# A change to a kernel

A Trainium2 kernel in raw Bass. Each change is traced through the code before it is run; then its result is given, and at the end why.

## The inputs

From the reference program:

~~~python
kernel_name = 'mk_prb_d1_jaxref_r8_616b84'
~~~

The reference program's inputs, by name, type and shape:

~~~text
L0_attn_x: float32 [4, 512, 128]
L0_attn_w_qkv: float32 [384, 128]
L0_attn_w_proj: float32 [128, 128]
L0_attn_b_proj: float32 [128]
L0_attn_rel_bias_table: float32 [32, 16]
L0_ffn_q_nw: float32 [255, 128]
L0_ffn_q_nb: float32 [255]
L0_ffn_q_w1: float32 [256, 128, 16]
L0_ffn_q_b1: float32 [256, 16]
L0_ffn_q_w2: float32 [256, 16, 128]
L0_ffn_q_b2: float32 [256, 128]
L0_ffn_k_nw: float32 [255, 128]
L0_ffn_k_nb: float32 [255]
L0_ffn_k_w1: float32 [256, 128, 16]
L0_ffn_k_b1: float32 [256, 16]
L0_ffn_k_w2: float32 [256, 16, 128]
L0_ffn_k_b2: float32 [256, 128]
L0_ffn_v_nw: float32 [255, 128]
L0_ffn_v_nb: float32 [255]
L0_ffn_v_w1: float32 [256, 128, 16]
L0_ffn_v_b1: float32 [256, 16]
L0_ffn_v_w2: float32 [256, 16, 128]
L0_ffn_v_b2: float32 [256, 128]
L0_ffn_f_nw: float32 [255, 128]
L0_ffn_f_nb: float32 [255]
L0_ffn_f_w1: float32 [256, 128, 16]
L0_ffn_f_b1: float32 [256, 16]
L0_ffn_f_w2: float32 [256, 16, 128]
L0_ffn_f_b2: float32 [256, 128]
~~~

## The kernel

This version passes the check below. Parts that the changes do not touch are left out, as marked.

~~~python
from contextlib import ExitStack
import concourse.bass as bass
from concourse import mybir
F32 = mybir.dt.float32
F32R = mybir.dt.float32r
BF16 = mybir.dt.bfloat16
I32 = mybir.dt.int32
ALU = mybir.AluOpType
ACT = mybir.ActivationFunctionType
X = mybir.AxisListType.X
P = 128
NB, NS = 4, 512
KT = NS // P
NT = NB * KT
H, D = 16, 8
HG = 4
HR = P // HG
NG = H // HG
BUCKETS = 32
SAT = 96
WIN = P + 2 * SAT
STRIP = 2 * NS - P
LEAVES, LW, NODES = 256, 16, 256
LB = P // LW
BLK = LEAVES // LB
TILES = NT + BLK
GT = 4
GROUPS = TILES // GT
GPS = GROUPS // NG
NTREE = 3
TF = 3
ROW = P + 4
WROW = 2 * P + 1
U = HG * KT
LAG = 6
SLOTS = U + LAG
STAGE_AT = [1, 2, 4, 6, 8, 9, 11, 13, 15, 16, 18, 20]
EPS_LN, EPS_SD = 1e-5, 1e-5
LOWEST = -3.0e38
C_ID, C_LQ, C_LK, C_HEAD, C_ONE, C_LEAF, C_B8, C_T, C_REV, C_N = 0, 128, 129, 130, 134, 138, 139, 171, 219, 347
CREDIT = {"ks": 1, "km": 1, "max": 2, "acc": 1, "osb": 1, "pv": 8, "p2": 17, "ot": 1, "pr": 1, "at": 1, "ex": 2,
          "yl": 1, "hh": 1, "hm": 1, "mk": 2, "yy": 1, "st": 16}
def window(kt):
    return max(0, P * kt - SAT), min(NS, P * kt + P + SAT)
def backward(a):
    (step, n), (one, cols) = a.ap
    return bass.AP(tensor=a.tensor, offset=a.offset + one * (cols - 1), ap=[[step, n], [-one, cols]])
def build(nc, x, wq, wk, wv, wp, bp, table, onehot, cf, cb, nw, nb, wl, b2, out):
    bias_hi = nc.dram_tensor("bias_hi", [H, 2 * NS], F32).ap()
    bias_lo = nc.dram_tensor("bias_lo", [H, 2 * NS], F32).ap()
    bias_bf = nc.dram_tensor("bias_bf", [H, 2 * NS], BF16).ap()
    xs = [nc.dram_tensor(f"xs{t}", [TILES * P, ROW], F32).ap() for t in range(NTREE)]
    ys = [nc.dram_tensor(f"ys{t}", [TILES * P, P], F32).ap() for t in range(NTREE)]
    ctx = ExitStack()
    with ctx:
        def sb(name, shape, dt=F32):
            return ctx.enter_context(nc.sbuf_tensor(name, shape, dt))
# ... lines 58 to 64 left out
        ks = sb("ks", [P, NS])
        pt = sb("pt", [P, 2, HG, NS])
        osb = sb("osb", [P, NS])
        v_all = sb("v_all", [P, NT, P])
        v_aug = sb("v_aug", [P, 2, KT, HG, HR])
        mx = sb("mx", [P, KT, P])
        att = sb("att", [P, KT, P])
        attT = sb("attT", [P, NS])
        acc = sb("acc", [P, NT, P])
# ... lines 74 to 82 left out
        xr = sb("xr", [P, NT, ROW])
        yt = sb("yt", [P, NTREE, NT, P])
# ... lines 85 to 88 left out
        hm = sb("hm", [P, GT, P])
        yl = sb("yl", [P, GT, P])
        low_s = sb("low_s", [P, 2, GT])
        slot = sb("slot", [P, NTREE + 1, NT], I32)
        leaf = sb("leaf", [P, NTREE + 1, NT], I32)
        ew = sb("ew", [P, (NTREE + 1) * TILES], I32)
        st = sb("st", [P, 8, NT])
        whole = sb("whole", [P, NT + BLK], I32)
        sm = sb("sm", [P, 5, TILES])
        flat = lambda a: a.rearrange("p a b -> p (a b)")
        t1, t2, t3 = flat(pt[:, 0]), flat(pt[:, 1]), flat(yt[:, 0])
        xn2T = flat(yt[:, 1])
        end = strip[:].rearrange("p a b -> p (a b)").bitcast(F32)
        tok = lambda a: a.rearrange("p (t c) -> p t c", c=P)
        f_hi = km[0:H, 0, 0:2].rearrange("p a b -> p (a b)")
        f_lo = km[0:H, 0, 2:4].rearrange("p a b -> p (a b)")
        f_bf = attT[0:H, :].bitcast(BF16)
        bpb = att[:, 0, :]
        tab_s = osb[0:BUCKETS, 0:H]
        ps = ctx.enter_context(nc.psum_tensor("ps", [P, 8, NS], F32))
        OB, WA, WB, BB = 4, 5, 6, 7
        bank = lambda i: ps[:, i, :]
        S = {n: ctx.enter_context(nc.semaphore(n)) for n in (
            "d_x d_c d_w d_u d_b d_f d_z d_n d_sc z_mx "
            "tick rt_in rt_out ones ln_sub ln_sq ln_out xT_ps xT_sb tab_ps tab_sb v_ps v_sb lg bit oh5 rk rt id wsc "
            "proj p1 mt p2 pv ot at pr h ex osb ats vr qs ks km max qs2 rc norm acc "
            "ld0 ld1 st xT xTs hh hr mk hm yy yl low "
            "g_y g_b t_ps t_sb s_ps s_mx s_ex pT_ps pT_sb o_ps y_sb y_add dv d_out").split()}
        LD = [S["ld0"], S["ld1"]]
        block = ctx.enter_context(nc.Block())
        @block.sync
        def _(sp):
            for n, k in CREDIT.items():
                sp.sem_inc(S[n], k)
            sp.dma_start(acc[:], x.rearrange("b (t p) c -> p (b t) c", p=P)).then_inc(S["d_x"], 16)
            sp.dma_start(cst[:], cf).then_inc(S["d_c"], 16)
            sp.dma_start(cbt[:], cb).then_inc(S["d_c"], 16)
            for i, t in enumerate((xTs, hr)):
                sp.dma_start(flat(t[0:BUCKETS]), onehot[:, i * NS:(i + 1) * NS]).then_inc(S["d_f"], 16)
            sp.dma_start(tab_s, table).then_inc(S["d_f"], 16)
            sp.dma_start(bpb, bass.AP(tensor=bp.tensor, offset=0, ap=[[0, P], [1, P]])).then_inc(S["d_w"], 16)
            for dst, src in ((wv_s, wv), (wp_s, wp), (wq_s, wq), (wk_s, wk)):
                sp.dma_start(dst[:], src).then_inc(S["d_w"], 16)
            for i, bucket in enumerate((BUCKETS // 2 - 1, BUCKETS - 1)):
                sp.dma_start(far[:, i, :], bass.AP(tensor=table.tensor, offset=bucket * H, ap=[[0, P], [1, H]])
# ... lines 134 to 145 left out
            for dst, tab in ((u_hi, bias_hi), (u_lo, bias_lo)):
                sp.dma_start(dst[:].bitcast(F32), bass.AP(tensor=tab.tensor, offset=NS - P - SAT,
                                                          ap=[[1, P], [2 * NS, H], [1, WIN]])).then_inc(S["d_u"], 16)
            sp.dma_start(strip[:], bass.AP(tensor=bias_bf.tensor, offset=0,
                                           ap=[[1, P], [2 * NS, H], [1, STRIP]])).then_inc(S["d_u"], 16)
            sp.wait_ge(S["ln_out"], 2)
            sp.dma_start(t3[:, 0:3 * NODES].rearrange("p (a n) -> p a n", n=NODES), nw[:, 0:3, :]).then_inc(S["d_n"], 16)
            sp.dma_start(t3[:, 3 * NODES:6 * NODES].rearrange("p (a n) -> p a n", n=NODES),
                         bass.AP(tensor=nb.tensor, offset=0, ap=[[0, P], [NODES, 3], [1, NODES]])).then_inc(S["d_n"], 16)
            def load(t, m, par, n):
                for k in range(GT):
                    e = sp.value_load(ew[0:1, bass.ds(n * GT + k, 1)], min_val=0, max_val=4 * BLK - 1)
                    sp.dma_start(wt[:, par, k, :], wl[bass.ds(e, 1), :, :].rearrange("a p c -> p (a c)")).then_inc(LD[par], 16)
                sp.dma_start(xl[:, par], xs[t][bass.ds(m * GT * P, GT * P), :].rearrange("(t p) c -> p t c", p=P)
                             ).then_inc(LD[par], 16)
            def store(t, m, n):
                sp.wait_ge(S["yl"], n + 1 + CREDIT["yl"])
                sp.dma_start(ys[t][bass.ds(m * GT * P, GT * P), :].rearrange("(t p) c -> p t c", p=P), yl[:]
                             ).then_inc(S["st"], 16)
            def tree(t, n0, following):
                with sp.Fori(0, GROUPS // 2 - 1) as i:
                    for par in range(2):
                        m = i * 2 + par
                        store(t, m, m + n0)
                        load(t, m + 2, par, m + (n0 + 2))
                if following is not None:
                    sp.wait_ge(S["d_sc"], 16 * NT * (following + 1))
                for par in range(2):
                    store(t, GROUPS - 2 + par, n0 + GROUPS - 2 + par)
                    if following is not None:
                        load(following, par, par, n0 + GROUPS + par)
            sp.wait_ge(S["d_sc"], 16 * NT)
            load(0, 0, 0, 0)
            load(0, 1, 1, 1)
            for t in range(NTREE):
                tree(t, t * GROUPS, t + 1 if t + 1 < NTREE else None)
            sp.wait_ge(S["acc"], NB + CREDIT["acc"])
            sp.dma_start(end[:, 0:NODES], nw[:, TF, :]).then_inc(S["d_n"], 16)
            sp.dma_start(end[:, NODES:2 * NODES], bass.AP(tensor=nb.tensor, offset=TF * NODES, ap=[[0, P], [1, NODES]])
                         ).then_inc(S["d_n"], 16)
            sp.wait_ge(S["d_sc"], 16 * NT * (TF + 1))
            load(0, 0, 0, TF * GROUPS)
            load(0, 1, 1, TF * GROUPS + 1)
            tree(0, TF * GROUPS, None)
            sp.wait_ge(S["g_b"], 16 * NT * 4)
            sp.dma_start(out.rearrange("b (t p) c -> p (b t) c", p=P), acc[:]).then_inc(S["d_out"], 16)
            sp.wait_ge(S["d_out"], 16)
        @block.gpsimd
        def _(pool):
            pool.memset(flat(mx[:]), 0.0).then_inc(S["z_mx"], 1)
            pool.memset(xr[:, :, P:ROW], 0.0).then_inc(S["ones"], 1)
            pool.memset(v_aug[:].rearrange("p a b c d -> p (a b c d)"), 1.0).then_inc(S["ones"], 1)
            def scatter(t):
                pool.wait_ge(S["id"], max(t + 1, NTREE))
                for k in range(NT):
                    pool.indirect_dma_start(out=xs[t % TF][:, :], out_offset=bass.IndirectOffsetOnAxis(ap=slot[:, t, k:k + 1], axis=0),
                                            in_=xr[:, k, :], in_offset=None).then_inc(S["d_sc"], 16)
                pool.wait_ge(S["d_sc"], 16 * NT * (t + 1))
            def gather(t, dst, add):
                pool.wait_ge(S["st"], 16 * GROUPS * (t + 1) + CREDIT["st"])
                for src, idx, g, op in ((ys[t % TF], slot, "g_y", ALU.add if add else ALU.bypass), (b2, leaf, "g_b", ALU.add)):
                    for k in range(NT):
                        pool.indirect_dma_start(out=dst[:, k, :], out_offset=None, in_=src[:, :],
                                                in_offset=bass.IndirectOffsetOnAxis(ap=idx[:, t, k:k + 1], axis=0),
                                                compute_op=op).then_inc(S[g], 16)
                    pool.wait_ge(S[g], 16 * NT * (t + 1))
            pool.wait_ge(S["d_z"], 16 * NTREE)
            for t in range(NTREE):
                scatter(t)
            for t in range(NTREE):
                gather(t, yt[:, t], False)
            scatter(TF)
            pool.wait_ge(S["y_add"], 1)
            gather(TF, acc, True)
        @block.vector
        def _(dve):
            V = nc.vector
            count = [0]
            def then(ins):
                count[0] += 1
                ins.then_inc(S["dv"], 1)
                dve.wait_ge(S["dv"], count[0])
            col = lambda c, n=1: cst[:, c:c + n]
            lg_bank = lambda k: bank(k).rearrange("p (t n) -> p t n", n=NODES)
            def norm(src, dst, k, diff, sq):
                then(V.tensor_reduce(st[:, k, :], src, X, ALU.add))
                then(V.tensor_scalar(st[:, k, :], st[:, k, :], -1.0 / P, None, ALU.mult))
                V.tensor_tensor(diff, src, st[:, k, :].unsqueeze(2).to_broadcast([P, NT, P]), ALU.add).then_inc(S["ln_sub"], 1)
                dve.wait_ge(S["ln_sq"], k // 2 + 1)
                then(V.tensor_reduce(st[:, k + 1, :], sq, X, ALU.add))
            def inverse_root(k, nth):
                v, r, e = st[:, k, :], st[:, 6, :], st[:, 7, :]
                dve.wait_ge(S["rt_in"], nth)
                dve.wait_ge(S["rt_out"], nth)
                then(V.reciprocal(r, st[:, 5, :]))
                then(V.tensor_tensor(e, r, r, ALU.mult))
                then(V.tensor_tensor(e, e, v, ALU.mult))
                then(V.tensor_scalar(e, e, -0.5, 1.5, ALU.mult, ALU.add))
                then(V.tensor_tensor(v, r, e, ALU.mult))
            dve.wait_ge(S["d_x"], 16)
            norm(acc[:], None, 0, tok(t1), tok(t2))
            V.tensor_scalar(st[:, 1, :], st[:, 1, :], 1.0 / P, EPS_LN, ALU.mult, ALU.add).then_inc(S["rt_in"], 1)
            inverse_root(1, 1)
            V.tensor_tensor(tok(t1), tok(t1), st[:, 1, :].unsqueeze(2).to_broadcast([P, NT, P]), ALU.mult).then_inc(S["ln_out"], 1)
            dve.wait_ge(S["ln_out"], 1)
            norm(tok(t1), None, 2, tok(t3), tok(t2))
            V.tensor_scalar(st[:, 3, :], st[:, 3, :], 1.0 / (P - 1), None, ALU.mult).then_inc(S["rt_in"], 1)
            dve.wait_ge(S["rt_out"], 2)
            then(V.tensor_scalar(st[:, 6, :], st[:, 5, :], 1e-18, None, ALU.max))
            then(V.reciprocal(st[:, 6, :], st[:, 6, :]))
            then(V.tensor_tensor(st[:, 6, :], st[:, 6, :], st[:, 3, :], ALU.mult))
            then(V.tensor_tensor(st[:, 6, :], st[:, 6, :], st[:, 5, :], ALU.add))
            V.tensor_scalar(st[:, 3, :], st[:, 6, :], 0.5, EPS_SD, ALU.mult, ALU.add).then_inc(S["rt_in"], 1)
            inverse_root(3, 3)
            V.tensor_tensor(xr[:, :, 0:P], tok(t3), st[:, 3, :].unsqueeze(2).to_broadcast([P, NT, P]), ALU.mult).then_inc(S["ln_out"], 1)
            dve.wait_ge(S["tab_ps"], 1)
            rev = ps[0:H, WA:WA + 2, :]
# ... lines 263 to 268 left out
            dve.wait_ge(S["d_c"], 32)
            V.tensor_copy(rev_r[:], col(C_REV, P)).then_inc(S["wsc"], 1)
            V.tensor_scalar(wq_s[:], wq_s[:], float(D) ** -0.5, None, ALU.mult).then_inc(S["wsc"], 1)
            V.tensor_tensor(acc[:], acc[:], bpb.unsqueeze(1).to_broadcast([P, NT, P]), ALU.add).then_inc(S["wsc"], 1)
            dve.wait_ge(S["ones"], 2)
            def route(t, nbv, bits, work):
# ... lines 275 to 330 left out
                dve.sem_inc(S["id"], 1)
# ... lines 332 to 338 left out
            def split_q(n, par):
                dve.wait_ge(S["h"], 2 * n + 1)
                dve.wait_ge(S["p2"], U * n + 1)
                V.scalar_tensor_tensor(qs[:, par], hq[:].bitcast(F32), col(C_LQ), bank(WA), ALU.mult, ALU.add
                                       ).then_inc(S["qs"], 1)
            def split_k(n, par):
                dve.wait_ge(S["h"], 2 * n + 2)
                dve.wait_ge(S["km"], HG * n + 1)
                V.scalar_tensor_tensor(ks[:], hq[:].bitcast(F32), col(C_LK), bank(WA), ALU.mult, ALU.add
                                       ).then_inc(S["ks"], 1)
                dve.wait_ge(S["ks"], n + 1 + CREDIT["ks"])
                for j in range(HG):
                    V.tensor_scalar(km[:, par, j], ks[:], col(C_HEAD + j), col(C_ONE + j), ALU.mult, ALU.add
                                    ).then_inc(S["km"], 1)
            def row_max(n, g, u):
                qt, j = divmod(u, HG)
                dve.wait_ge(S["p1"], U * n + u + 1)
                dve.sem_inc(S["tick"], 1)
                b0 = P * qt
                V.tensor_tensor_reduce(out=bank(u % 2), in0=bank(u % 2), in1=strip[:, HG * g + j, b0:b0 + NS],
                                       scale=1.0, scalar=LOWEST, op0=ALU.add, op1=ALU.max,
                                       accum_out=mx[:, qt, HR * j + 24:HR * j + 25]).then_inc(S["max"], 1)
            def sub_max(n, par):
                dve.wait_ge(S["mt"], n + 1)
                V.tensor_tensor(qs[:, par], qs[:, par].bitcast(F32), bank(WB), ALU.subtract).then_inc(S["qs2"], 1)
            def normalise(n, b, g):
# ... lines 365 to 367 left out
                o = bank(WB).rearrange("p (t j r) -> p t j r", t=KT, r=HR)
                V.reciprocal(rc[:], o[:, :, :, D]).then_inc(S["rc"], 1)
                dve.wait_ge(S["rc"], n + 1)
                a = att[:, :, g * HG * D:(g + 1) * HG * D].rearrange("p t (j d) -> p t j d", d=D)
                V.tensor_tensor(a, o[:, :, :, 0:D], rc[:].unsqueeze(3).to_broadcast([P, KT, HG, D]), ALU.mult
                                ).then_inc(S["norm"], 1)
            def add_out(b):
                dve.wait_ge(S["pr"], b + 1 + CREDIT["pr"])
                a = acc[:, bass.ds(b * KT, KT), :]
                V.tensor_tensor(a, a, bank(WB).rearrange("p (t c) -> p t c", c=P), ALU.add).then_inc(S["acc"], 1)
            def stage(k, n, half, par, t):
                if k == 0:
                    dve.wait_ge(LD[par], half * (16 * (GT + 1)) + 16 * (GT + 1))
                    dve.wait_ge(S["mk"], n + 1)
                    V.tensor_scalar(low_s[:, par, :].unsqueeze(2), xl[:, par, :, bass.ds(t + P, 1)], 1.0, None, ALU.mult).then_inc(S["low"], 1)
                elif k == 2:
                    dve.wait_ge(S["mk"], n + 1 + CREDIT["mk"])
                    dve.wait_ge(S["hr"], n + 1)
                    dve.wait_ge(S["yy"], n + CREDIT["yy"])
                    V.scalar_tensor_tensor(flat(hm[:]), bank(BB), col(C_LEAF), flat(hr[:]), ALU.is_equal, ALU.mult
                                           ).then_inc(S["hm"], 1)
                elif k == 3:
                    dve.wait_ge(S["yy"], n + 1 + CREDIT["yy"])
                    dve.wait_ge(S["st"], 16 * n + CREDIT["st"])
                    V.tensor_copy(flat(yl[:]), bank(BB)).then_inc(S["yl"], 1)
            def step(b, g, nxt, tree):
                n = b * NG + g
                par = g % 2
                sub_max(n, par)
                if nxt:
                    split_q(n + 1, 1 - par)
                    split_k(n + 1, 1 - par)
                if g > 0:
                    normalise(n - 1, b, g - 1)
                for slot_ in range(SLOTS):
                    if slot_ >= LAG and nxt:
                        row_max(n + 1, nxt[1], slot_ - LAG)
                    if tree is not None and slot_ in STAGE_AT:
                        r, k = divmod(STAGE_AT.index(slot_), 4)
                        i = GPS * g + r
                        stage(k, tree * GROUPS + i, tree * (GROUPS // 2) + i // 2, i % 2, tree)
                if g == NG - 1:
                    normalise(n, b, g)
                    add_out(b)
            dve.wait_ge(S["d_u"], 48)
            split_q(0, 0)
            split_k(0, 0)
            dve.wait_ge(S["d_z"], 16 * NTREE)
            for u in range(U):
                row_max(0, 0, u)
            with dve.Fori(0, NTREE) as b:
                for g in range(NG):
                    step(b, g, (b, g + 1) if g + 1 < NG else (b + 1, 0), b)
            for g in range(NG):
                step(NB - 1, g, (NB - 1, g + 1) if g + 1 < NG else None, None)
            for i in range(NT):
                dve.wait_ge(S["s_ps"], i + 1)
                V.tensor_reduce(st[:, 6, i:i + 1], bank(i % 2), X, ALU.max, negate=True).then_inc(S["s_mx"], 1)
                dve.wait_ge(S["o_ps"], i + 1)
                then(V.reciprocal(st[:, 7, i:i + 1], st[:, 5, i:i + 1]))
                V.scalar_tensor_tensor(xr[:, i, 0:P], ps[:, OB, (i % KT) * P:(i % KT + 1) * P], st[:, 7, i:i + 1],
                                       xr[:, i, 0:P], ALU.mult, ALU.add).then_inc(S["y_sb"], 1)
            dve.wait_ge(S["y_sb"], NT)
            V.tensor_tensor(acc[:], acc[:], xr[:, :, 0:P], ALU.add).then_inc(S["y_add"], 1)
            dve.wait_ge(S["d_n"], 64)
            nbf = end[:, NODES:2 * NODES]
            then(V.tensor_scalar(nbf, nbf, -1.0, None, ALU.mult))
            bits_f = end[:, 1024:3072].bitcast(BF16).rearrange("p (t n) -> p t n", n=NODES)
            route(TF, nbf, bits_f, end[:, 3072:5120])
            with dve.Fori(0, GROUPS // 2) as i:
                for par in range(2):
                    for k in range(4):
                        n = i * 2 + (NTREE * GROUPS + par)
                        stage(k, n, i + NTREE * GROUPS // 2, par, 0)
        @block.scalar
        def _(act):
            A = nc.scalar
            def root(nth, k):
                act.wait_ge(S["rt_in"], nth)
                A.activation(st[:, 5, :], st[:, k, :], ACT.Sqrt).then_inc(S["rt_out"], 1)
            for k, (src, dst) in enumerate(((t1, t2), (t3, t2))):
                act.wait_ge(S["ln_sub"], k + 1)
                A.activation(dst, src, ACT.Square).then_inc(S["ln_sq"], 1)
                if k == 0:
                    root(1, 1)
                else:
                    root(2, 3)
                    root(3, 3)
            for k in range(4):
                act.wait_ge(S["xT_ps"], k + 1)
                A.activation(xnT[:, k * NS:(k + 1) * NS], bank(k), ACT.Copy).then_inc(S["xT_sb"], 1)
            for k in range(4):
                act.wait_ge(S["v_ps"], k + 1)
                A.activation(flat(v_all[:, 4 * k:4 * k + 4, :]), bank(k), ACT.Copy).then_inc(S["v_sb"], 1)
            for k in range(4):
                act.wait_ge(S["xT_ps"], 4 + k + 1)
                A.activation(xn2T[:, k * NS:(k + 1) * NS], bank(4 + k), ACT.Copy).then_inc(S["xT_sb"], 1)
            def high(n, which):
                act.wait_ge(S["proj"], 2 * n + which + 1)
                if which == 0:
                    act.wait_ge(S["ks"], n + CREDIT["ks"])
                else:
                    act.wait_ge(S["qs"], n + 1)
                A.activation(hq[:], bank(WA), ACT.Copy).then_inc(S["h"], 1)
            def values(n, b, g, par):
                act.wait_ge(S["pv"], KT * n + 4)
                A.activation(v_aug[:, par, :, :, 0:D],
                             v_all[:, bass.ds(b * KT, KT), g * HG * D:(g + 1) * HG * D].rearrange("p t (j d) -> p t j d", d=D),
                             ACT.Copy).then_inc(S["vr"], 1)
            def exps(n, g, u):
                kt, j = divmod(u, HG)
                act.wait_ge(S["p2"], U * n + u + 1 + CREDIT["p2"])
                act.wait_ge(S["pv"], KT * n + kt - 1 + CREDIT["pv"])
                lo, hi = window(kt)
                cuts = [(a, b_, c) for a, b_, c in ((0, lo, far[:, 1, HG * g + j:HG * g + j + 1]), (lo, hi, 0.0),
# ... lines 483 to 485 left out
                last.then_inc(S["ex"], 1)
            def stage(k, n, par, func):
                if k == 0:
                    act.wait_ge(S["xT"], n + 1)
                    act.wait_ge(S["hh"], n + CREDIT["hh"])
                    A.activation(flat(xTs[:]), bank(BB), ACT.Copy).then_inc(S["xTs"], 1)
                elif k == 1:
                    act.wait_ge(S["hh"], n + 1 + CREDIT["hh"])
                    act.wait_ge(S["hm"], n + CREDIT["hm"])
                    for i in range(GT):
                        last = A.activation(hr[:, i, :], ps[:, BB, i * P:(i + 1) * P], func, bias=wt[:, par, i, 2 * P:WROW])
                    last.then_inc(S["hr"], 1)
            def step(b, g, nxt, tree):
                n = b * NG + g
                if nxt:
                    high(n + 1, 0)
                for slot_ in range(SLOTS):
                    if slot_ < U:
                        exps(n, g, slot_)
                    if slot_ == 1 and nxt:
                        high(n + 1, 1)
                    if slot_ == 10 and nxt:
                        values(n + 1, nxt[0], nxt[1], (g + 1) % 2)
                    if tree is not None and slot_ in STAGE_AT:
                        r, k = divmod(STAGE_AT.index(slot_), 4)
                        i = GPS * g + r
                        stage(k, tree * GROUPS + i, i % 2, ACT.Relu)
                act.wait_ge(S["pv"], KT * n + KT + CREDIT["pv"])
                act.wait_ge(S["ot"], n + CREDIT["ot"])
                A.activation(osb[:], bank(OB), ACT.Copy).then_inc(S["osb"], 1)
                if g == NG - 1:
                    act.wait_ge(S["at"], b + 1 + CREDIT["at"])
                    act.wait_ge(S["pr"], b + CREDIT["pr"])
                    A.activation(attT[:], bank(WB), ACT.Copy).then_inc(S["ats"], 1)
            act.wait_ge(S["ones"], 2)
            high(0, 0)
            high(0, 1)
            values(0, 0, 0, 0)
            act.wait_ge(S["d_b"], 48)
            act.wait_ge(S["wsc"], 3)
            with act.Fori(0, NTREE) as b:
                for g in range(NG):
                    step(b, g, (b, g + 1) if g + 1 < NG else (b + 1, 0), b)
            for g in range(NG):
                step(NB - 1, g, (NB - 1, g + 1) if g + 1 < NG else None, None)
            for t in range(8):
                act.wait_ge(S["t_ps"], t + 1)
                A.activation(flat(pt[:, t % 2])[:, t // 2 * NS:(t // 2 + 1) * NS], bank(t % 8), ACT.Copy,
                             scale=float(P) ** -0.5 if t % 2 == 0 else 1.0).then_inc(S["t_sb"], 1)
            for i in range(NT):
                act.wait_ge(S["s_mx"], i + 1)
                if i >= 1:
                    act.wait_ge(S["pT_ps"], i)
                A.activation(ks[:], bank(i % 2), ACT.Exp, bias=st[:, 6, i:i + 1], accum_out=st[:, 5, i:i + 1]
                             ).then_inc(S["s_ex"], 1)
                act.wait_ge(S["pT_ps"], i + 1)
                if i >= 1:
                    act.wait_ge(S["o_ps"], i)
                A.activation(osb[:], bank(2 + i % 2), ACT.Copy).then_inc(S["pT_sb"], 1)
            for k in range(4):
                act.wait_ge(S["xT_ps"], 8 + k + 1)
                A.activation(xnT[:, k * NS:(k + 1) * NS], bank(4 + k), ACT.Copy).then_inc(S["xT_sb"], 1)
            with act.Fori(0, GROUPS // 2) as i:
                for par in range(2):
                    for k in range(4):
                        stage(k, i * 2 + (NTREE * GROUPS + par), par, ACT.Gelu)
        @block.tensor
        def _(pe):
            T = nc.tensor
            ident = cst[:, C_ID:C_ID + P]
            quarter = lambda b_, k: ps[:, b_, k * P:(k + 1) * P]
            pe.wait_ge(S["d_f"], 48)
            for i, t in enumerate((xTs, hr)):
                b_ = WA + i
                last = T.matmul(ps[0:H, b_, :], tab_s, flat(t[0:BUCKETS]), start=True, stop=True)
            last.then_inc(S["tab_ps"], 1)
            pe.wait_ge(S["tab_sb"], 3)
            pe.wait_ge(S["d_c"], 32)
            def transposes(src, b0, done):
                for k in range(4):
                    for i in range(4):
                        last = T.transpose(quarter(b0 + k, i), src(4 * k + i), ident)
                    last.then_inc(S[done], 1)
            pe.wait_ge(S["ln_out"], 1)
            transposes(lambda i: tok(t1)[:, i, :], 0, "xT_ps")
# ... lines 571 to 577 left out
            transposes(lambda i: xr[:, i, 0:P], 4, "xT_ps")
            def logits(t, src, w):
                for k in range(8):
                    for i in range(2):
                        last = T.matmul(ps[:, k, i * NODES:(i + 1) * NODES], src[:, (2 * k + i) * P:(2 * k + i + 1) * P], w,
                                        start=True, stop=True)
                    last.then_inc(S["lg"], 1)
            def ranks(t, work):
                wb = work.bitcast(BF16)
                o = wb[:, 30 * NT:62 * NT].rearrange("p (t n) -> p t n", n=BLK)
                tri, ones = cbt[:, 0], cbt[:, 1]
                pe.wait_ge(S["oh5"], t + 1)
                T.matmul(bank(0), tri, wb[:, 30 * NT:62 * NT], start=True, stop=False)
                for i in range(NT - 1):
                    T.matmul(ps[:, 0, (i + 1) * BLK:], ones, o[:, i:i + 1, :].to_broadcast([P, NT - 1 - i, BLK]),
                             start=False, stop=i == NT - 2)
                for i in range(NT):
                    last = T.matmul(ps[:, 1, 0:BLK], ones, o[:, i, :], start=i == 0, stop=i == NT - 1)
                last.then_inc(S["rk"], 1)
# ... lines 597 to 604 left out
            def project(n, b, g, which):
                if which == 0:
                    pe.wait_ge(S["ks"], n + CREDIT["ks"])
                else:
                    pe.wait_ge(S["qs"], n + 1)
                T.matmul(bank(WA), (wq_s, wk_s)[which][:, g, :], xnT[:, bass.ds(b * NS, NS)], start=True, stop=True
                         ).then_inc(S["proj"], 1)
            def scores_q(n, u, par):
                qt, j = divmod(u, HG)
                if u == 0:
                    pe.wait_ge(S["qs"], n + 1)
                if u < HG:
                    pe.wait_ge(S["km"], HG * n + j + 1 + CREDIT["km"])
                pe.wait_ge(S["max"], U * n + u - 1 + CREDIT["max"])
                T.matmul(bank(u % 2), qs[:, par, qt * P:(qt + 1) * P], backward(km[:, par, j, :]), start=True, stop=True
                         ).then_inc(S["p1"], 1)
# ... lines 621 to 669 left out
            def stage(k, n, half, par):
                if k == 0:
                    pe.wait_ge(LD[par], half * (16 * (GT + 1)) + 16 * (GT + 1))
                    pe.wait_ge(S["yl"], n + CREDIT["yl"])
                    for i in range(GT):
                        last = T.transpose(quarter(BB, i), xl[:, par, i, 0:P], ident)
                    last.then_inc(S["xT"], 1)
                elif k == 1:
                    pe.wait_ge(S["xTs"], n + 1)
                    for i in range(GT):
                        last = T.matmul(quarter(BB, i), wt[:, par, i, 0:P], xTs[:, i, :], start=True, stop=True)
                    last.then_inc(S["hh"], 1)
                elif k == 2:
                    pe.wait_ge(S["hr"], n + 1)
                    pe.wait_ge(S["low"], n + 1)
                    for i in range(GT):
                        last = T.transpose(quarter(BB, i), low_s[:, par, i:i + 1].to_broadcast([P, P]), ident)
                    last.then_inc(S["mk"], 1)
                else:
                    pe.wait_ge(S["hm"], n + 1 + CREDIT["hm"])
                    for i in range(GT):
                        last = T.matmul(quarter(BB, i), hm[:, i, :], wt[:, par, i, P:2 * P], start=True, stop=True)
                    last.then_inc(S["yy"], 1)
            def step(b, g, nxt, tree):
                n = b * NG + g
                par = g % 2
                max_rows(n, b, g)
                if nxt:
                    project(n + 1, nxt[0], nxt[1], 0)
                for slot_ in range(SLOTS):
                    if slot_ < U:
                        scores_k(n, g, slot_, par)
                    if slot_ == 1 and nxt:
                        project(n + 1, nxt[0], nxt[1], 1)
                    if slot_ == 2 and g > 0:
                        tokens_first(n - 1, False)
                    if tree is not None and slot_ in STAGE_AT:
                        r, k = divmod(STAGE_AT.index(slot_), 4)
                        i = GPS * g + r
                        stage(k, tree * GROUPS + i, tree * (GROUPS // 2) + i // 2, i % 2)
                    if slot_ >= LAG and nxt:
                        scores_q(n + 1, slot_ - LAG, 1 - par)
                    if slot_ >= 6 and slot_ % 4 == 2 and slot_ // 4 <= KT:
                        weigh(n, slot_ // 4 - 1, par)
                if g == NG - 1:
                    tokens_first(n, True)
                    output(b)
            pe.wait_ge(S["wsc"], 3)
            pe.wait_ge(S["rt"], NTREE)
            project(0, 0, 0, 0)
            project(0, 0, 0, 1)
# ... lines 721 to 725 left out
                    step(b, g, (b, g + 1) if g + 1 < NG else (b + 1, 0), b)
            for g in range(NG):
                step(NB - 1, g, (NB - 1, g + 1) if g + 1 < NG else None, None)
            pe.wait_ge(S["acc"], NB + CREDIT["acc"])
            pe.wait_ge(S["g_b"], 16 * NT * 3)
            pe.wait_ge(S["yl"], NTREE * GROUPS + CREDIT["yl"])
            for t in range(8):
                for i in range(KT):
                    last = T.transpose(quarter(t, i), yt[:, t % 2, t // 2 * KT + i, :], ident)
                last.then_inc(S["t_ps"], 1)
            pe.wait_ge(S["t_sb"], 8)
            qT, kT = flat(pt[:, 0]), flat(pt[:, 1])
            for i in range(NT):
                b_ = i // KT
                if i >= 2:
                    pe.wait_ge(S["s_ex"], i - 1)
                T.matmul(bank(i % 2), qT[:, i * P:(i + 1) * P], kT[:, b_ * NS:(b_ + 1) * NS], start=True, stop=True
                         ).then_inc(S["s_ps"], 1)
                pe.wait_ge(S["s_ex"], i + 1)
                if i >= 2:
                    pe.wait_ge(S["pT_sb"], i - 1)
                for k in range(KT):
                    last = T.transpose(quarter(2 + i % 2, k), ks[:, k * P:(k + 1) * P], ident)
                last.then_inc(S["pT_ps"], 1)
                pe.wait_ge(S["pT_sb"], i + 1)
                if i >= KT:
                    pe.wait_ge(S["y_sb"], i - KT + 1)
                for k in range(KT):
                    last = T.matmul(quarter(OB, i % KT), osb[:, k * P:(k + 1) * P], yt[:, 2, b_ * KT + k, :],
                                    start=k == 0, stop=k == KT - 1)
                last.then_inc(S["o_ps"], 1)
            pe.wait_ge(S["y_sb"], NT)
            transposes(lambda i: xr[:, i, 0:P], 4, "xT_ps")
            pe.wait_ge(S["xT_sb"], 12)
            pe.wait_ge(S["d_n"], 64)
            logits(TF, xnT, end[:, 0:NODES])
            ranks(TF, end[:, 3072:5120])
            pe.wait_ge(S["rt"], TF + 1)
            with pe.Fori(0, GROUPS // 2) as i:
                for par in range(2):
                    for k in range(4):
                        stage(k, i * 2 + (NTREE * GROUPS + par), i + NTREE * GROUPS // 2, par)
def bucket_of(distance):
    import numpy as np
    edges = np.array([1, 2, 3, 4, 5, 6, 7, 8, 12, 16, 23, 32, 46, 64, 91])
    return (distance > 0) * (BUCKETS // 2) + np.searchsorted(edges, np.abs(distance), side="right")
def constants():
    import numpy as np
    p = np.arange(P)
    c = np.zeros((P, C_N), np.float32)
    c[:, C_ID:C_ID + P] = np.eye(P)
    c[:, C_LQ] = -((p % HR >= 2 * D) & (p % HR < 3 * D)).astype(np.float32)
    c[:, C_LK] = -((p % HR >= D) & (p % HR < 2 * D)).astype(np.float32)
    for j in range(HG):
# ... lines 780 to 789 left out
def kernel(**inp):
# ... lines 791 to 797 left out
    def spread(w_part, parts):
        o = np.zeros((P, NG, HG, HR), np.float32)
        v = w_part.T.reshape(P, NG, HG, D)
        for k in range(parts):
            o[:, :, :, k * D:(k + 1) * D] = v
        return o.reshape(P, NG, P)
# ... lines 804 to 807 left out
    wl = np.zeros((4, BLK, P, WROW), np.float32)
    b2 = np.zeros((4 * LEAVES, P), np.float32)
# ... lines 810 to 823 left out
    args = [nc.dram_tensor(f"in_{k}", v.shape, mybir.dt.from_np(v.dtype), kind="ExternalInput").ap() for k, v in arrays.items()]
    out = nc.dram_tensor("out", (NB, NS, P), F32, kind="ExternalOutput").ap()
# ... lines 826 to 829 left out
~~~

## The check

Each version is built for the chip and then run in the instruction-level simulator with its race detector on. The run must end, and the outputs must be finite and agree with the reference within bounds. A version can fail by a data race, a semaphore race, a deadlock, NaN or inf, wrong values, a read of memory that it has not written, or a refusal by the build. The simulator fills memory that was never written with NaN and refuses most reads of bytes that still belong to an earlier tile.

## Change 1, to the kernel above

~~~diff
--- before.py
+++ after.py
@@ -39,7 +39,11 @@
 LOWEST = -3.0e38
 C_ID, C_LQ, C_LK, C_HEAD, C_ONE, C_LEAF, C_B8, C_T, C_REV, C_N = 0, 128, 129, 130, 134, 138, 139, 171, 219, 347
 CREDIT = {"ks": 1, "km": 1, "max": 2, "acc": 1, "osb": 1, "pv": 8, "p2": 17, "ot": 1, "pr": 1, "at": 1, "ex": 2,
-          "yl": 1, "hh": 1, "hm": 1, "mk": 2, "yy": 1, "st": 16}
+          "yl": 1, "hh": 1, "hm": 1, "mk": 2, "yy": 1, "st": 16,
+          "f_xs": 2, "f_h": 2, "f_hr": 2, "f_hm": 2, "f_y": 2, "f_yl": 2, "f_st0": 16, "f_st1": 16}
+FG = 4
+F_PE = "x0 x1 h0 m0 x2 h1 m1 x3 y0 h2 m2 y1 h3 m3 y2 y3".split()
+F_DVE = "x0 x1 x2 m0 x3 m1 y0 m2 y1 m3 y2 y3".split()
 def window(kt):
     return max(0, P * kt - SAT), min(NS, P * kt + P + SAT)
 def backward(a):
@@ -105,6 +109,11 @@
         f_bf = attT[0:H, :].bitcast(BF16)
         bpb = att[:, 0, :]
         tab_s = osb[0:BUCKETS, 0:H]
+        b_ex, b_pT = (ks[:], flat(mx[:])), (osb[:], attT[:])
+        f_wt = end[:, 0:FG * GT * WROW].rearrange("p (q t c) -> p q t c", q=FG, c=WROW)
+        f_xl = end[:, FG * GT * WROW:FG * GT * (WROW + ROW)].rearrange("p (q t c) -> p q t c", q=FG, c=ROW)
+        f_xTs, f_hr, f_hm, f_yl = (tuple(pt[:, k // 2, k % 2 * 2 + i].rearrange("p (t c) -> p t c", c=P)
+                                         for i in range(2)) for k in range(4))
         ps = ctx.enter_context(nc.psum_tensor("ps", [P, 8, NS], F32))
         OB, WA, WB, BB = 4, 5, 6, 7
         bank = lambda i: ps[:, i, :]
@@ -113,9 +122,16 @@
             "tick rt_in rt_out ones ln_sub ln_sq ln_out xT_ps xT_sb tab_ps tab_sb v_ps v_sb lg bit oh5 rk rt id wsc "
             "proj p1 mt p2 pv ot at pr h ex osb ats vr qs ks km max qs2 rc norm acc "
             "ld0 ld1 st xT xTs hh hr mk hm yy yl low "
-            "g_y g_b t_ps t_sb s_ps s_mx s_ex pT_ps pT_sb o_ps y_sb y_add dv d_out").split()}
+            "fx0 fx1 fx2 fx3 fw0 fw1 fw2 fw3 f_st0 f_st1 f_x f_xs f_h f_hr f_m f_hm f_y f_yl "
+            "g_y g_b g_o0 g_o1 g_o2 g_o3 t_ps t_sb s_ps s_mx s_ex pT_ps pT_sb o_ps y_sb y_add dv d_out").split()}
         LD = [S["ld0"], S["ld1"]]
+        FX, FW = ([S[f"{n}{q}"] for q in range(FG)] for n in ("fx", "fw"))
+        FST = [S["f_st0"], S["f_st1"]]
         block = ctx.enter_context(nc.Block())
+        def f_weights(eng, m, q, tiles):
+            for k in tiles:
+                e = eng.value_load(ew[0:1, bass.ds(m * GT + (TF * TILES + k), 1)], min_val=0, max_val=4 * BLK - 1)
+                eng.dma_start(f_wt[:, q, k, :], wl[bass.ds(e, 1), :, :].rearrange("a p c -> p (a c)")).then_inc(FW[q], 16)
         @block.sync
         def _(sp):
             for n, k in CREDIT.items():
@@ -174,6 +190,9 @@
                     store(t, GROUPS - 2 + par, n0 + GROUPS - 2 + par)
                     if following is not None:
                         load(following, par, par, n0 + GROUPS + par)
+            def f_rows(m, q):
+                sp.dma_start(f_xl[:, q], xs[0][bass.ds(m * GT * P, GT * P), :].rearrange("(t p) c -> p t c", p=P)
+                             ).then_inc(FX[q], 16)
             sp.wait_ge(S["d_sc"], 16 * NT)
             load(0, 0, 0, 0)
             load(0, 1, 1, 1)
@@ -183,13 +202,30 @@
             sp.dma_start(end[:, 0:NODES], nw[:, TF, :]).then_inc(S["d_n"], 16)
             sp.dma_start(end[:, NODES:2 * NODES], bass.AP(tensor=nb.tensor, offset=TF * NODES, ap=[[0, P], [1, NODES]])
                          ).then_inc(S["d_n"], 16)
+            sp.wait_ge(S["id"], TF + 1)
+            for q in range(FG):
+                f_weights(sp, q, q, range(GT))
             sp.wait_ge(S["d_sc"], 16 * NT * (TF + 1))
-            load(0, 0, 0, TF * GROUPS)
-            load(0, 1, 1, TF * GROUPS + 1)
-            tree(0, TF * GROUPS, None)
-            sp.wait_ge(S["g_b"], 16 * NT * 4)
-            sp.dma_start(out.rearrange("b (t p) c -> p (b t) c", p=P), acc[:]).then_inc(S["d_out"], 16)
-            sp.wait_ge(S["d_out"], 16)
+            for q in range(FG):
+                f_rows(q, q)
+            def f_store(m, q):
+                sp.wait_ge(S["f_yl"], m + 1 + CREDIT["f_yl"])
+                sp.dma_start(ys[0][bass.ds(m * GT * P, GT * P), :].rearrange("(t p) c -> p t c", p=P), f_yl[q % 2]
+                             ).then_inc(FST[q % 2], 16)
+            with sp.Fori(0, GROUPS // FG - 1) as i:
+                for q in range(FG):
+                    m = i * FG + q
+                    sp.wait_ge(S["f_m"], m + 1)
+                    f_rows(m + FG, q)
+                    sp.wait_ge(S["f_y"], m + 1 + CREDIT["f_y"])
+                    f_weights(sp, m + FG, q, range(GT // 2))
+                    f_store(m, q)
+            for q in range(FG):
+                f_store(GROUPS - FG + q, q)
+            for b in range(NB):
+                sp.wait_ge(S[f"g_o{b}"], 16 * KT)
+                sp.dma_start(out[b].rearrange("(t p) c -> p t c", p=P), acc[:, b * KT:(b + 1) * KT, :]).then_inc(S["d_out"], 16)
+            sp.wait_ge(S["d_out"], 16 * NB)
         @block.gpsimd
         def _(pool):
             pool.memset(flat(mx[:]), 0.0).then_inc(S["z_mx"], 1)
@@ -201,22 +237,29 @@
                     pool.indirect_dma_start(out=xs[t % TF][:, :], out_offset=bass.IndirectOffsetOnAxis(ap=slot[:, t, k:k + 1], axis=0),
                                             in_=xr[:, k, :], in_offset=None).then_inc(S["d_sc"], 16)
                 pool.wait_ge(S["d_sc"], 16 * NT * (t + 1))
-            def gather(t, dst, add):
+            def fetch(dst, src, idx, op, done):
+                pool.indirect_dma_start(out=dst, out_offset=None, in_=src[:, :],
+                                        in_offset=bass.IndirectOffsetOnAxis(ap=idx, axis=0), compute_op=op).then_inc(done, 16)
+            def gather(t, dst):
                 pool.wait_ge(S["st"], 16 * GROUPS * (t + 1) + CREDIT["st"])
-                for src, idx, g, op in ((ys[t % TF], slot, "g_y", ALU.add if add else ALU.bypass), (b2, leaf, "g_b", ALU.add)):
+                for src, idx, g, op in ((ys[t], slot, "g_y", ALU.bypass), (b2, leaf, "g_b", ALU.add)):
                     for k in range(NT):
-                        pool.indirect_dma_start(out=dst[:, k, :], out_offset=None, in_=src[:, :],
-                                                in_offset=bass.IndirectOffsetOnAxis(ap=idx[:, t, k:k + 1], axis=0),
-                                                compute_op=op).then_inc(S[g], 16)
+                        fetch(dst[:, k, :], src, idx[:, t, k:k + 1], op, S[g])
                     pool.wait_ge(S[g], 16 * NT * (t + 1))
             pool.wait_ge(S["d_z"], 16 * NTREE)
             for t in range(NTREE):
                 scatter(t)
             for t in range(NTREE):
-                gather(t, yt[:, t], False)
+                gather(t, yt[:, t])
             scatter(TF)
             pool.wait_ge(S["y_add"], 1)
-            gather(TF, acc, True)
+            for k in range(NT):
+                fetch(acc[:, k, :], b2, leaf[:, TF, k:k + 1], ALU.add, S["g_b"])
+            pool.wait_ge(S["g_b"], 16 * NT * (TF + 1))
+            for q in range(2):
+                pool.wait_ge(FST[q], 16 * (GROUPS // 2) + CREDIT["f_st0"])
+            for k in range(NT):
+                fetch(acc[:, k, :], ys[0], slot[:, TF, k:k + 1], ALU.add, S[f"g_o{k // KT}"])
         @block.vector
         def _(dve):
             V = nc.vector
@@ -420,13 +463,16 @@
                     step(b, g, (b, g + 1) if g + 1 < NG else (b + 1, 0), b)
             for g in range(NG):
                 step(NB - 1, g, (NB - 1, g + 1) if g + 1 < NG else None, None)
-            for i in range(NT):
-                dve.wait_ge(S["s_ps"], i + 1)
-                V.tensor_reduce(st[:, 6, i:i + 1], bank(i % 2), X, ALU.max, negate=True).then_inc(S["s_mx"], 1)
-                dve.wait_ge(S["o_ps"], i + 1)
-                then(V.reciprocal(st[:, 7, i:i + 1], st[:, 5, i:i + 1]))
-                V.scalar_tensor_tensor(xr[:, i, 0:P], ps[:, OB, (i % KT) * P:(i % KT + 1) * P], st[:, 7, i:i + 1],
-                                       xr[:, i, 0:P], ALU.mult, ALU.add).then_inc(S["y_sb"], 1)
+            for i in range(NT + 3):
+                if i < NT:
+                    dve.wait_ge(S["s_ps"], i + 1)
+                    V.tensor_reduce(st[:, 6, i:i + 1], bank(i % 2), X, ALU.max, negate=True).then_inc(S["s_mx"], 1)
+                if i >= 3:
+                    r = i - 3
+                    dve.wait_ge(S["o_ps"], r + 1)
+                    then(V.reciprocal(st[:, 7, r:r + 1], st[:, 5, r:r + 1]))
+                    V.scalar_tensor_tensor(xr[:, r, 0:P], ps[:, OB + r % KT, 0:P], st[:, 7, r:r + 1],
+                                           xr[:, r, 0:P], ALU.mult, ALU.add).then_inc(S["y_sb"], 1)
             dve.wait_ge(S["y_sb"], NT)
             V.tensor_tensor(acc[:], acc[:], xr[:, :, 0:P], ALU.add).then_inc(S["y_add"], 1)
             dve.wait_ge(S["d_n"], 64)
@@ -434,11 +480,24 @@
             then(V.tensor_scalar(nbf, nbf, -1.0, None, ALU.mult))
             bits_f = end[:, 1024:3072].bitcast(BF16).rearrange("p (t n) -> p t n", n=NODES)
             route(TF, nbf, bits_f, end[:, 3072:5120])
-            with dve.Fori(0, GROUPS // 2) as i:
-                for par in range(2):
-                    for k in range(4):
-                        n = i * 2 + (NTREE * GROUPS + par)
-                        stage(k, n, i + NTREE * GROUPS // 2, par, 0)
+            with dve.Fori(0, GROUPS // FG) as i:
+                for what in F_DVE:
+                    q = int(what[1])
+                    m, par = i * FG + q, q % 2
+                    if what[0] == "x":
+                        dve.wait_ge(S["f_x"], m + 1)
+                        dve.wait_ge(S["f_h"], m - 1 + CREDIT["f_h"])
+                        V.tensor_copy(flat(f_xTs[par]), bank(par)).then_inc(S["f_xs"], 1)
+                    elif what[0] == "m":
+                        dve.wait_ge(S["f_m"], m + 1)
+                        dve.wait_ge(S["f_hr"], m + 1 + CREDIT["f_hr"])
+                        dve.wait_ge(S["f_y"], m - 1 + CREDIT["f_y"])
+                        V.scalar_tensor_tensor(flat(f_hm[par]), bank(4 + par), col(C_LEAF), flat(f_hr[par]), ALU.is_equal, ALU.mult
+                                               ).then_inc(S["f_hm"], 1)
+                    else:
+                        dve.wait_ge(S["f_y"], m + 1 + CREDIT["f_y"])
+                        dve.wait_ge(FST[par], i * (16 * FG // 2) + (16 * (q // 2) + CREDIT["f_st0"]))
+                        V.tensor_copy(flat(f_yl[par]), bank(6 + par)).then_inc(S["f_yl"], 1)
         @block.scalar
         def _(act):
             A = nc.scalar
@@ -532,23 +591,41 @@
                 act.wait_ge(S["t_ps"], t + 1)
                 A.activation(flat(pt[:, t % 2])[:, t // 2 * NS:(t // 2 + 1) * NS], bank(t % 8), ACT.Copy,
                              scale=float(P) ** -0.5 if t % 2 == 0 else 1.0).then_inc(S["t_sb"], 1)
-            for i in range(NT):
-                act.wait_ge(S["s_mx"], i + 1)
+            for i in range(NT + 1):
+                if i < NT:
+                    act.wait_ge(S["s_mx"], i + 1)
+                    if i >= 2:
+                        act.wait_ge(S["pT_ps"], i - 1)
+                    A.activation(b_ex[i % 2], bank(i % 2), ACT.Exp, bias=st[:, 6, i:i + 1], accum_out=st[:, 5, i:i + 1]
+                                 ).then_inc(S["s_ex"], 1)
                 if i >= 1:
                     act.wait_ge(S["pT_ps"], i)
-                A.activation(ks[:], bank(i % 2), ACT.Exp, bias=st[:, 6, i:i + 1], accum_out=st[:, 5, i:i + 1]
-                             ).then_inc(S["s_ex"], 1)
-                act.wait_ge(S["pT_ps"], i + 1)
-                if i >= 1:
-                    act.wait_ge(S["o_ps"], i)
-                A.activation(osb[:], bank(2 + i % 2), ACT.Copy).then_inc(S["pT_sb"], 1)
+                    if i >= 3:
+                        act.wait_ge(S["o_ps"], i - 2)
+                    A.activation(b_pT[(i - 1) % 2], bank(2 + (i - 1) % 2), ACT.Copy).then_inc(S["pT_sb"], 1)
             for k in range(4):
                 act.wait_ge(S["xT_ps"], 8 + k + 1)
                 A.activation(xnT[:, k * NS:(k + 1) * NS], bank(4 + k), ACT.Copy).then_inc(S["xT_sb"], 1)
-            with act.Fori(0, GROUPS // 2) as i:
-                for par in range(2):
-                    for k in range(4):
-                        stage(k, i * 2 + (NTREE * GROUPS + par), par, ACT.Gelu)
+            def f_hidden(i, q):
+                m = i * FG + q
+                act.wait_ge(S["f_h"], m + 1 + CREDIT["f_h"])
+                act.wait_ge(S["f_hm"], m - 1 + CREDIT["f_hm"])
+                for k in range(GT):
+                    last = A.activation(f_hr[q % 2][:, k, :], ps[:, 2 + q % 2, k * P:(k + 1) * P], ACT.Gelu,
+                                        bias=f_wt[:, q, k, 2 * P:WROW])
+                last.then_inc(S["f_hr"], 1)
+            def f_next(i, q):
+                act.wait_ge(S["f_y"], i * FG + (q + 1 + CREDIT["f_y"]))
+                f_weights(act, i * FG + (q + FG), q, range(GT // 2, GT))
+            with act.Fori(0, GROUPS // FG - 1) as i:
+                for q in range(FG - 1):
+                    f_hidden(i, q)
+                f_next(i, 0)
+                f_hidden(i, FG - 1)
+                for q in range(1, FG):
+                    f_next(i, q)
+            for q in range(FG):
+                f_hidden(GROUPS // FG - 1, q)
         @block.tensor
         def _(pe):
             T = nc.tensor
@@ -735,25 +812,33 @@
                 last.then_inc(S["t_ps"], 1)
             pe.wait_ge(S["t_sb"], 8)
             qT, kT = flat(pt[:, 0]), flat(pt[:, 1])
-            for i in range(NT):
-                b_ = i // KT
+            def b_scores(i):
                 if i >= 2:
                     pe.wait_ge(S["s_ex"], i - 1)
-                T.matmul(bank(i % 2), qT[:, i * P:(i + 1) * P], kT[:, b_ * NS:(b_ + 1) * NS], start=True, stop=True
+                T.matmul(bank(i % 2), qT[:, i * P:(i + 1) * P], kT[:, i // KT * NS:(i // KT + 1) * NS], start=True, stop=True
                          ).then_inc(S["s_ps"], 1)
+            def b_weigh(i):
+                pe.wait_ge(S["pT_sb"], i + 1)
+                if i >= KT:
+                    pe.wait_ge(S["y_sb"], i - KT + 1)
+                for k in range(KT):
+                    last = T.matmul(quarter(OB + i % KT, 0), b_pT[i % 2][:, k * P:(k + 1) * P], yt[:, 2, i // KT * KT + k, :],
+                                    start=k == 0, stop=k == KT - 1)
+                last.then_inc(S["o_ps"], 1)
+            b_scores(0)
+            b_scores(1)
+            for i in range(NT):
                 pe.wait_ge(S["s_ex"], i + 1)
                 if i >= 2:
                     pe.wait_ge(S["pT_sb"], i - 1)
                 for k in range(KT):
-                    last = T.transpose(quarter(2 + i % 2, k), ks[:, k * P:(k + 1) * P], ident)
+                    last = T.transpose(quarter(2 + i % 2, k), b_ex[i % 2][:, k * P:(k + 1) * P], ident)
                 last.then_inc(S["pT_ps"], 1)
-                pe.wait_ge(S["pT_sb"], i + 1)
-                if i >= KT:
-                    pe.wait_ge(S["y_sb"], i - KT + 1)
-                for k in range(KT):
-                    last = T.matmul(quarter(OB, i % KT), osb[:, k * P:(k + 1) * P], yt[:, 2, b_ * KT + k, :],
-                                    start=k == 0, stop=k == KT - 1)
-                last.then_inc(S["o_ps"], 1)
+                if i + 2 < NT:
+                    b_scores(i + 2)
+                if i >= 1:
+                    b_weigh(i - 1)
+            b_weigh(NT - 1)
             pe.wait_ge(S["y_sb"], NT)
             transposes(lambda i: xr[:, i, 0:P], 4, "xT_ps")
             pe.wait_ge(S["xT_sb"], 12)
@@ -761,10 +846,34 @@
             logits(TF, xnT, end[:, 0:NODES])
             ranks(TF, end[:, 3072:5120])
             pe.wait_ge(S["rt"], TF + 1)
-            with pe.Fori(0, GROUPS // 2) as i:
-                for par in range(2):
-                    for k in range(4):
-                        stage(k, i * 2 + (NTREE * GROUPS + par), i + NTREE * GROUPS // 2, par)
+            with pe.Fori(0, GROUPS // FG) as i:
+                for what in F_PE:
+                    q = int(what[1])
+                    m, par = i * FG + q, q % 2
+                    if what[0] == "x":
+                        pe.wait_ge(FX[q], i * 16 + 16)
+                        pe.wait_ge(S["f_xs"], m - 1 + CREDIT["f_xs"])
+                        for k in range(GT):
+                            last = T.transpose(quarter(par, k), f_xl[:, q, k, 0:P], ident)
+                        last.then_inc(S["f_x"], 1)
+                    elif what[0] == "h":
+                        pe.wait_ge(FW[q], i * (16 * GT) + 16 * GT)
+                        pe.wait_ge(S["f_xs"], m + 1 + CREDIT["f_xs"])
+                        pe.wait_ge(S["f_hr"], m - 1 + CREDIT["f_hr"])
+                        for k in range(GT):
+                            last = T.matmul(quarter(2 + par, k), f_wt[:, q, k, 0:P], f_xTs[par][:, k, :], start=True, stop=True)
+                        last.then_inc(S["f_h"], 1)
+                    elif what[0] == "m":
+                        pe.wait_ge(S["f_hm"], m - 1 + CREDIT["f_hm"])
+                        for k in range(GT):
+                            last = T.transpose(quarter(4 + par, k), f_xl[:, q, k, P:P + 1].to_broadcast([P, P]), ident)
+                        last.then_inc(S["f_m"], 1)
+                    else:
+                        pe.wait_ge(S["f_hm"], m + 1 + CREDIT["f_hm"])
+                        pe.wait_ge(S["f_yl"], m - 1 + CREDIT["f_yl"])
+                        for k in range(GT):
+                            last = T.matmul(quarter(6 + par, k), f_hm[par][:, k, :], f_wt[:, q, k, P:2 * P], start=True, stop=True)
+                        last.then_inc(S["f_y"], 1)
 def bucket_of(distance):
     import numpy as np
     edges = np.array([1, 2, 3, 4, 5, 6, 7, 8, 12, 16, 23, 32, 46, 64, 91])
~~~

### Trace

1. Hunks in order.
- Constants: eight new CREDIT entries (six of 2, f_st0/f_st1 of 16), FG=4, orders F_PE and F_DVE.
- Views: b_ex=(ks, mx), b_pT=(osb, attT), f_wt and f_xl inside `end`, four pairs of [P,4,128] views inside pt.
- Semaphores: fx0-3, fw0-3, f_st*, f_x…f_yl, g_o0-3; helper f_weights.
- SP: weights after `id`, rows after `d_sc`, a four-slot ring of loads and stores, four output DMAs.
- Pool: `fetch`; the last gather adds b2 first, then ys[0].
- DVE, ACT, PE attention: skewed pipeline, outputs in banks 4-7.
- DVE, ACT, PE final feed-forward: four-slot loop over banks 0-7; ACT also loads weights.

2. Extents. GROUPS = 48/4 = 12, so loops run 3 trips, or 2 for refills. f_wt takes 16·257 = 4112 words and f_xl 16·132 = 2112, ending at 6224. `strip` receives the bf16 table as H·STRIP = 16·896 elements, or 7168 fp32 words. It fits. In pt, k//2 is 0..1 and k%2*2+i is 0..3: eight disjoint 512-word views. The largest ew index is 11·4+144+3 = 191 of 192; the old index (36+m)·4+k is the same number.

3. Can the early weight DMA hit live data in `end`? It overwrites words 0..4111, which held node weights, biases, bits and part of `work`. SP waits `S["id"], TF + 1`. PE's reads feed `lg` and `rk`, which route consumes before its indices exist; `dve.sem_inc(S["id"], 1)` is printed, the body above it is left out. The old loads of ew were ordered only through pool's wait on id and then d_sc, so id already covered ew. Rows at 4112..6223 overlap `work` up to 5120 and come later, after d_sc. No printed line reads `end` in route's role after id. The unseen body is not guessed at.

4. Attention, PE. Scores 0 and 1 fill banks 0 and 1. At i=0: s_ex≥1, transpose to bank 2, b_scores(2) needs s_ex≥1, which says exp 0 left bank 0; DVE's maximum of bank 0 preceded it through s_mx. At i=2: pT_sb≥1 says copy 0 left bank 2; b_scores(4) needs s_ex≥3; b_weigh(1) needs pT_sb≥2. At i=15: no new scores, b_weigh(14) needs y_sb≥11, so r=10, the earlier user of bank 6, is done. Afterwards b_weigh(15) needs y_sb≥12.

5. Attention, ACT and DVE. ACT i=2 waits pT_ps≥1, so ks is free; it then copies item 1 into attT. At i=3 copy 2 goes into osb after o_ps≥1, when weigh 0 has read it. At i=16 only copy 15 remains. DVE at i=3 takes maximum 3, then o_ps≥1 for r=0; i=18 finishes r=15. Could this cycle? DVE i waits weigh i-3, which PE issues in trip i-2 after s_ex≥i-1. That needs maximum i-2, already done. Weigh i needs y_sb i-3, made at DVE trip i-1, which needs only scores i-1. It closes.

6. Are mx and attT free? PE reads mx in max_rows, left out, and attT in output, left out, but ACT waits t_ps, which PE raises after `S["acc"], NB + CREDIT["acc"]` and after those instructions. The TensorE page of the Trainium skill has matmuls completing in program order. mx is not used afterwards. Row sums st[:,5,r] reach DVE through s_ex, PE and o_ps.

7. Feed-forward buffers, m=0,1,2. PE x waits f_xs≥m+1: 1, 2 met by credit; m=2 needs copy 0 gone from bank 0. h waits f_xs≥m+3, so copy m is done, and f_hr≥m+1, so Gelu m-2 left bank 2+par. DVE x waits f_h≥m+1 before rewriting f_xTs. ACT waits f_hm≥m+1 before rewriting f_hr. The DVE product waits f_y≥m+1 before rewriting f_hm. y waits f_yl≥m+1 before bank 6+par. Mask banks 4+par wait f_hm≥m+1. At m=11 the same offsets hold. No two engines share a bank without such a pair. Four activations with one increment on the last rest on ScalarE's strict FIFO.

8. Rings. fx: one DMA of 16 per slot per trip; PE waits 16, 32, 48, and SP refills only after `f_m` m+1, when both x and m have read the slot. fw: 64 per trip, SP tiles 0-1, ACT tiles 2-3, both after f_y of m. Can one engine's increments stand in for the other's? The threshold 128 needs all eight, and the next trip's increments wait for f_y, beyond PE's wait. Gelu's bias read precedes f_hm, so precedes f_y. It closes. Stores: DVE y waits FST[par] at 16·(2i+q//2)+16, every earlier store of that parity.

9. Deadlock in the orders. PE x0 x1 h0 m0 x2 h1 m1 x3 y0 against DVE x0 x1 x2 m0 x3 m1 y0: y0 needs product 0, which needs h0 and m0 and stands behind DVE's x2, which needs PE's x2; all of these precede y0. DVE m2 follows DVE y0 and PE m2 precedes y1; fine. ACT's f_next(0) precedes Gelu 3 and needs y0, which PE issues before h3. DVE m3 needs h3, which follows y1, whose product is done. Trip 1: h at m=4 needs fw0=128, from SP after y0 and ACT before Gelu 3. SP issues rows for m=5 only after store 0's wait, and yl 0 needs nothing later. The last trip has no refills: SP and ACT loop 2 trips, PE and DVE 3.

10. PSUM taken over from route: PE waits rt≥4 and FX[0], which follows d_sc and id, so ranks banks 0-1 are released before x0. The mask operand is `f_xl[:, q, k, P:P + 1].to_broadcast([P, P])`, column P+0 as `stage(..., 0)` read, of the same shape as low_s had.

11. Pool end. b2 is added after y_add; the wait g_b≥1024 orders it before the ys adds, as the DMA page of the Trainium skill demands for accumulating DMAs. leaf[TF] is covered by the id wait in scatter(TF), as slot is. FST must reach 96+16 for each parity: six stores each. g_o b gets four DMAs, 64, and SP waits 64. ys[0]'s earlier gather ended before PE's g_b≥768.

12. No fault was found in the printed lines. The riskiest new access is the weight DMA into `end` right after routing, closed by `sp.wait_ge(S["id"], TF + 1)` as far as route's tail is printed. The forecast is a pass, with residual doubt on the left-out body of route.

Verdict before the run: it passes the check (chance of passing: 85 in 100).

### Result

The version passed the check.

## Why change 1 passed

A near version failed with a data race:

~~~text
PsumBankConflict: PSUM bank conflict (core 0): DVE READ(ps) and the earlier PE WRITE(ps) both use PSUM bank 4, partitions 0-31, and nothing orders them: the earlier instruction is PE instruction #2299 and engine DVE is only synchronized with PE instructions through #2290.
Prior Instruction I-7274 :  PE Matmult out=[dt.float32@ps_set+2176:[[4096, 128], [1, 128]]] in=[dt.float32@yt_set+4480:[[6144, 128], [1, 128]], dt.float32@attT_set+384:[[512, 128], [1, 128]]] start_tensor_calc=False stop_tensor_calc=True tile_size=(128, 128) tile_position=(0, 0)  update:S[o_ps]++1
[cut]
~~~

From that version to this one:

~~~diff
--- before.py
+++ after.py
@@ -472,5 +472,5 @@
                     dve.wait_ge(S["o_ps"], r + 1)
                     then(V.reciprocal(st[:, 7, r:r + 1], st[:, 5, r:r + 1]))
-                    V.scalar_tensor_tensor(xr[:, r, 0:P], ps[:, OB, (r % KT) * P:(r % KT + 1) * P], st[:, 7, r:r + 1],
+                    V.scalar_tensor_tensor(xr[:, r, 0:P], ps[:, OB + r % KT, 0:P], st[:, 7, r:r + 1],
                                            xr[:, r, 0:P], ALU.mult, ALU.add).then_inc(S["y_sb"], 1)
             dve.wait_ge(S["y_sb"], NT)
@@ -823,5 +823,5 @@
                     pe.wait_ge(S["y_sb"], i - KT + 1)
                 for k in range(KT):
-                    last = T.matmul(quarter(OB, i % KT), b_pT[i % 2][:, k * P:(k + 1) * P], yt[:, 2, i // KT * KT + k, :],
+                    last = T.matmul(quarter(OB + i % KT, 0), b_pT[i % 2][:, k * P:(k + 1) * P], yt[:, 2, i // KT * KT + k, :],
                                     start=k == 0, stop=k == KT - 1)
                 last.then_inc(S["o_ps"], 1)
~~~

The easiest place to break is the attention tail. DVE now handles item r three trips late (`if i >= 3: r = i - 3`), while PE runs `b_weigh(i - 1)` ahead. PE can therefore write one item's output while DVE still reads an earlier item's.

The near version kept all outputs in bank 4, in separate quarters. Its message names a PE write at 2176 = 4·512 + 128, so quarter 1. yt offset 4480 and attT offset 384 make it the last matmul of item 1. Nine PE instructions separate #2290 from #2299: four transposes, one score matmul and four weigh matmuls, so the DVE read is likely item 0's, after `o_ps`≥1. The columns differ, but the bank is the same.

The rule, from the message and the PSUM page alike, is that bank and quadrant decide, not address. On a chip that page gives `PSUM_COLLISION` for such a pair; not run there.

This version uses `quarter(OB + i % KT, 0)` and `ps[:, OB + r % KT, 0:P]`. Item 1 is in bank 5, and item 4 returns to bank 4 only after `y_sb`≥1, by `pe.wait_ge(S["y_sb"], i - KT + 1)`.

The original kernel shared bank 4 safely: DVE's maximum i+1 followed read i, and PE's weigh i+1 needed it through `s_mx`, `s_ex` and `pT_sb`.

The trace in hindsight. The forecast was right. Step 4 decided it: weigh 14 waits for `y_sb`≥11, so r=10 has left bank 6. Step 12 nevertheless ranked the weight DMA as riskiest, and no step said why one shared bank would fail.

Step 8's "fw: 64 per trip, SP tiles 0-1, ACT tiles 2-3, both after f_y of m" is true of refills only: the first fill is `f_weights(sp, q, q, range(GT))`, all four tiles from SP, before any f_y. Its conclusion stands.

Step 5's "which needs only scores i-1" is too narrow: DVE trip i-1 also waits for `o_ps`≥i-3 before it raises `y_sb`. PE issues that weigh, i-4, earlier in its own order, so there is still no cycle.

Steps 3 and 6 rested partly on left-out lines (route, max_rows, output). The pass settles those doubts for the simulator's check only.

To carry over. When a PE–DVE PSUM handoff is skewed so that PE runs items ahead, check that items in flight use different banks, not just different columns, and that the reuse wait matches the number of banks.
